# A change to a kernel

A Trainium2 kernel in Tile. Each change is traced through the code before it is run; then its result is given, and at the end why.

## The inputs

From the reference program:

~~~python
kernel_name = 'mk_conv_preact_d2_conv_nhwc384_e00607'
def setup_inputs(seed: int = 0):
    np.random.seed(seed)
    _w = jnp.asarray
    def _rec_inputs():
        import jax
        import jax.numpy as jnp
        _gk = jax.random.key(seed)
        x = -0.000357 + 1 * jax.random.normal(jax.random.fold_in(_gk, 1), (16, 56, 56, 384), jnp.float32)
        return x
    x = _rec_inputs()
    def _L0_conv_setup():
        import math
        import jax, jax.numpy as jnp
        import numpy as np
        WINDOW = 7
        N_HEAD = 12
        DIM_HEAD = 32
        DIM = 384
        SHIFT = True
        BATCH, H, W = (16, 56, 56)
        def _create_mask(ws, d, upper_lower, left_right):
            m = np.zeros((ws * ws, ws * ws), dtype=np.float32)
            if upper_lower:
                m[-d * ws:, :-d * ws] = 1
                m[:-d * ws, -d * ws:] = 1
            if left_right:
                m = m.reshape(ws, ws, ws, ws)
                m[:, -d:, :, :-d] = float('-inf')
                m[:, :-d, :, -d:] = float('-inf')
                m = m.reshape(ws * ws, ws * ws)
            return m
        _D = WINDOW // 2
        UL_MASK = jnp.asarray(_create_mask(WINDOW, _D, True, False) > 0)
        LR_MASK = jnp.asarray(_create_mask(WINDOW, _D, False, True) > 0)
        def _pos_index():
            idx = np.stack(np.meshgrid(np.arange(WINDOW), np.arange(WINDOW), indexing='ij'), -1).reshape(-1, 2)
            dist = idx[None, :, :] - idx[:, None, :] + (WINDOW - 1)
            return jnp.asarray(dist[..., 0] * (2 * WINDOW - 1) + dist[..., 1])
        POS = _pos_index()
        key = jax.random.key(seed)
        k1, k2, k3, k4, k5 = jax.random.split(key, 5)
        scale = 1.0 / math.sqrt(DIM)
        return {'x': jax.random.normal(k1, (BATCH, H, W, DIM), dtype=jnp.float32), 'w_qkv': jax.random.normal(k2, (3 * N_HEAD * DIM_HEAD, DIM), dtype=jnp.float32) * scale, 'w_out': jax.random.normal(k3, (DIM, N_HEAD * DIM_HEAD), dtype=jnp.float32) * scale, 'b_out': jax.random.normal(k4, (DIM,), dtype=jnp.float32) * 0.01, 'rel_pos_table': jax.random.normal(k5, ((2 * WINDOW - 1) ** 2, N_HEAD), dtype=jnp.float32) * 0.02}
    _L0_conv_all = _L0_conv_setup()
    _L0_conv_in = {k: v for k, v in _L0_conv_all.items() if k in ('w_qkv', 'w_out', 'b_out', 'rel_pos_table', )}
    del _L0_conv_all
    def _L1_conv_setup():
        import jax, jax.numpy as jnp
        import numpy as np
        from jax import lax
        key = jax.random.key(seed)
        k1, k2 = jax.random.split(key)
        x = jax.random.normal(k1, (16, 112, 112, 384), dtype=jnp.float32)
        w = jax.random.normal(k2, (3, 3, 384, 1), dtype=jnp.float32)
        return {'x': x, 'w': w}
    _L1_conv_all = _L1_conv_setup()
    _L1_conv_in = {k: v for k, v in _L1_conv_all.items() if k in ('w', )}
    del _L1_conv_all
    return {
        "x": x,
        "L0_conv_w_qkv": _L0_conv_in["w_qkv"],
        "L0_conv_w_out": _L0_conv_in["w_out"],
        "L0_conv_b_out": _L0_conv_in["b_out"],
        "L0_conv_rel_pos_table": _L0_conv_in["rel_pos_table"],
        "L1_conv_w": _L1_conv_in["w"],
    }
~~~

## The kernel

This version passes the check below.

~~~python
import math
from contextlib import ExitStack
import concourse.bass as bass
import concourse.tile as tile
from concourse import mybir
from concourse.masks import make_identity
from concourse._compat import with_exitstack
F32 = mybir.dt.float32
AF = mybir.ActivationFunctionType
ALU = mybir.AluOpType
AX = mybir.AxisListType
WIN = 7
SHIFT = WIN // 2
GROUPS = 32
EPS = 1e-5
NEG = -1.0e30
def group_blocks(nch, gsize, P=128):
    n = nch // P
    return [
        (k, m)
        for m in range(n)
        for k in range(n)
        if (k * P) // gsize <= ((m + 1) * P - 1) // gsize and (m * P) // gsize <= ((k + 1) * P - 1) // gsize
    ]
@with_exitstack
def kernel_body(
    ctx: ExitStack,
    tc: tile.TileContext,
    x: bass.AP,
    w_qkv: bass.AP,
    w_out: bass.AP,
    b_out: bass.AP,
    rel_table: bass.AP,
    w_dw: bass.AP,
    gmat: bass.AP,
    wmask: bass.AP,
    out: bass.AP,
):
    nc = tc.nc
    P = 128
    B, H, W, C = x.shape
    NH = rel_table.shape[1]
    D = C // NH
    NC = C // P
    HPC = P // D
    T = WIN * WIN
    NS = H // WIN
    NW = W // WIN
    ST = WIN * W
    UW = 4
    UPS = NW // UW
    NU = NS * UPS
    HT = 64
    BR = 14
    NB = H // BR
    R = W + SHIFT
    LT = 2 * W
    NL = -(-ST // LT)
    QT = HT + T
    OT = 2 * W
    LG = 2
    QSCALE = 1.0 / math.sqrt(D)
    REL = 2 * WIN - 1
    GS = C // GROUPS
    const = ctx.enter_context(tc.tile_pool(name="const", bufs=1))
    dram = ctx.enter_context(tc.tile_pool(name="dram", bufs=3, space=bass.MemoryType.DRAM))
    xpool = ctx.enter_context(tc.tile_pool(name="x", bufs=11))
    io = ctx.enter_context(tc.tile_pool(name="io", bufs=3))
    two = ctx.enter_context(tc.tile_pool(name="two", bufs=2))
    vpool = ctx.enter_context(tc.tile_pool(name="v", bufs=6))
    ptpool = ctx.enter_context(tc.tile_pool(name="pt", bufs=4))
    bpool = ctx.enter_context(tc.tile_pool(name="xb", bufs=2))
    opool = ctx.enter_context(tc.tile_pool(name="o", bufs=5))
    ypool = ctx.enter_context(tc.tile_pool(name="y", bufs=2))
    hpool = ctx.enter_context(tc.tile_pool(name="hp", bufs=2))
    small = ctx.enter_context(tc.tile_pool(name="small", bufs=2))
    ps_s = ctx.enter_context(tc.tile_pool(name="ps_s", bufs=1, space=bass.MemoryType.PSUM))
    ps = ctx.enter_context(tc.tile_pool(name="ps", bufs=4, space=bass.MemoryType.PSUM))
    def bank(name):
        return ps.tile([P, 512], F32, tag="mm", name=name)
    ident = const.tile([P, P], F32, tag="ident", name="ident")
    make_identity(nc, ident)
    bo_sb = const.tile([P, NC], F32, tag="bo", name="bo_sb")
    for c in range(NC):
        nc.scalar.dma_start(bo_sb[:, c : c + 1], b_out[c * P : (c + 1) * P].unsqueeze(1))
    power = const.tile([P, 1], F32, tag="power", name="power")
    nc.gpsimd.memset(power, -0.5)
    wq_t = const.tile([P, NC, 3 * C], F32, tag="wq", name="wq_t")
    wo_t = const.tile([P, NC, C], F32, tag="wo", name="wo_t")
    dw_t = const.tile([P, NC, 9], F32, tag="dw", name="dw_t")
    bias = const.tile([P, 2, NH, 2, T], F32, tag="bias", name="bias")
    xn = const.tile([P, NC, NW, HT], F32, tag="xn", name="xn")
    qk = const.tile([P, 2 * NC, ST + HT - T], F32, tag="qk", name="qk")
    nc.gpsimd.memset(xn, 0.0)
    nc.gpsimd.memset(qk[:, :, ST:], 0.0)
    xls = [const.tile([P, NL, C], F32, tag=f"xl{n}", name=f"xl{n}") for n in range(2)]
    for xl in xls:
        nc.gpsimd.memset(xl[:, NL - 1, :], 0.0)
    es = [const.tile([P, NH, 2, HT], F32, tag=f"e{n}", name=f"e{n}") for n in range(2)]
    for e in es:
        nc.gpsimd.memset(e, 0.0)
    def load_weights():
        for dst, src in ((wq_t, w_qkv), (wo_t, w_out)):
            for r in range(src.shape[0] // P):
                wl = io.tile([P, LG, C], F32, tag="io", name="wl")
                nc.scalar.dma_start(wl[:, 0, :], src[r * P : (r + 1) * P, :])
                pw = bank("pw")
                for c in range(NC):
                    nc.tensor.transpose(pw[:, c * P : (c + 1) * P], wl[:, 0, c * P : (c + 1) * P], ident)
                nc.vector.tensor_copy(
                    dst[:, :, r * P : (r + 1) * P], pw[:, : NC * P].rearrange("p (c q) -> p c q", c=NC)
                )
    def load_depthwise():
        wl = [io.tile([P, LG, C], F32, tag="io", name=f"dwl{n}")[:9, 0, :] for n in range(3)]
        nc.scalar.dma_start(wl[0], w_dw.rearrange("a b c o -> (a b) (c o)"))
        nc.vector.tensor_scalar(wl[1], wl[0], -1.0, 1.0, ALU.max, ALU.min)
        nc.vector.tensor_scalar(wl[0], wl[1], 0.0, None, ALU.is_gt)
        nc.vector.tensor_scalar(wl[2], wl[1], 0.0, None, ALU.is_lt)
        nc.vector.tensor_tensor(wl[0], wl[0], wl[2], ALU.subtract)
        nc.vector.tensor_tensor(wl[0], wl[0], wl[1], ALU.subtract)
        nc.vector.tensor_tensor(wl[0], wl[0], wl[1], ALU.add)
        pw = bank("pdw")
        for c in range(NC):
            nc.tensor.transpose(pw[:, c * 9 : (c + 1) * 9], wl[0][:, c * P : (c + 1) * P], ident[:9, :9])
        nc.vector.tensor_copy(dw_t, pw[:, : NC * 9].rearrange("p (c t) -> p c t", c=NC))
    def load_bias():
        rel = io.tile([P, LG * C], F32, tag="io", name="rel")[:, : T * NH]
        nc.gpsimd.memset(rel, 0.0)
        flat = rel.rearrange("q (a n) -> q a n", a=WIN)
        for q in range(T):
            qr, qc = divmod(q, WIN)
            first = (WIN - 1 - qr) * REL + (WIN - 1 - qc)
            row = rel_table[first : first + 1, :]
            src = bass.AP(
                tensor=row.tensor,
                offset=row.offset,
                ap=[[NH, 1], [REL * NH, WIN], [1, WIN * NH]],
            )
            (nc.gpsimd if q % 2 else nc.scalar).dma_start(flat[q : q + 1], src)
        nc.gpsimd.dma_start(flat[HT : HT + T], flat[0:T])
        mask = io.tile([P, LG * C], F32, tag="io", name="mask")[:, : 2 * T].rearrange("q (v k) -> q v k", v=2)
        nc.gpsimd.memset(mask, 0.0)
        for w in range(2):
            nc.gpsimd.dma_start(mask[w * HT : w * HT + T], wmask[0:T, :, 0:T])
        rel_n = rel.rearrange("q (k j i) -> q i j k", j=NC, i=HPC)
        for v in range(2):
            for w in range(2):
                for i in range(HPC):
                    nc.vector.tensor_tensor(
                        bias[:, v, i * NC : (i + 1) * NC, w, :],
                        rel_n[:, i],
                        mask[:, v].unsqueeze(1).to_broadcast([P, NC, T]),
                        ALU.add,
                    )
    stats, coefs, parts = {}, {}, {}
    def norm_gather(key):
        st = stats.pop(key)
        name = "%d_%d" % key
        mv = small.tile([P, NC, 2], F32, tag="mv", name=f"mv{name}")
        for c in range(NC):
            nc.vector.bn_aggr(mv[:, c, :], st[:, c].rearrange("p s k -> p (s k)"))
        if key[0]:
            nc.vector.tensor_tensor(mv[:, :, 0], mv[:, :, 0], bo_sb, ALU.add)
        by_channel = dram.tile([C, 2], F32, tag="mvd", name=f"mvd{name}")
        nc.gpsimd.dma_start(by_channel.rearrange("(c p) k -> p c k", p=P), mv)
        gt = small.tile([GROUPS, GS, 2], F32, tag="gt", name=f"gt{name}")
        nc.gpsimd.dma_start(gt.rearrange("g n k -> g (n k)"), by_channel.rearrange("(g n) k -> g (n k)", n=GS))
        parts[key] = gt
    def norm_scale(key):
        gt = parts.pop(key)
        name = "%d_%d" % key
        g = small.tile([GROUPS, 4], F32, tag="g", name=f"g{name}")
        mean, var, rstd, shift = (g[:, n : n + 1] for n in range(4))
        dev = small.tile([GROUPS, GS], F32, tag="dev", name=f"dev{name}")
        pool = nc.gpsimd
        def fold(x):
            n = GS
            while n > 1:
                half = n // 2
                pool.tensor_tensor(x[:, :half], x[:, :half], x[:, n - half : n], ALU.add)
                n -= half
        pool.tensor_copy(dev, gt[:, :, 0])
        fold(dev)
        pool.tensor_scalar(mean, dev[:, 0:1], 1.0 / GS, None, ALU.mult)
        pool.tensor_tensor(dev, gt[:, :, 0], mean.to_broadcast([GROUPS, GS]), ALU.subtract)
        pool.tensor_tensor(dev, dev, dev, ALU.mult)
        pool.tensor_tensor(dev, dev, gt[:, :, 1], ALU.add)
        fold(dev)
        pool.tensor_scalar(var, dev[:, 0:1], 1.0 / GS, EPS, ALU.mult, ALU.add)
        pool.tensor_tensor(rstd, var, power[:GROUPS], ALU.pow)
        pool.tensor_tensor(shift, mean, rstd, ALU.mult)
        pool.tensor_scalar(shift, shift, -1.0, None, ALU.mult)
        both = small.tile([GROUPS, GS, 2], F32, tag="both", name=f"both{name}")
        pool.tensor_copy(both, g[:, 2:4].unsqueeze(1).to_broadcast([GROUPS, GS, 2]))
        by_channel = dram.tile([C, 2], F32, tag="cod", name=f"cod{name}")
        nc.gpsimd.dma_start(by_channel.rearrange("(g n) k -> g (n k)", n=GS), both.rearrange("g n k -> g (n k)"))
        coef = small.tile([P, NC, 2], F32, tag="coef", name=f"coef{name}", bufs=4)
        nc.gpsimd.dma_start(coef, by_channel.rearrange("(c p) k -> p c k", p=P))
        coefs[key] = coef
    xs = {}
    def fetch(s):
        b, r = divmod(s, NS)
        xl = xls[s % 2]
        first = r * WIN + SHIFT
        for odd in range(2):
            t, end = 0, (WIN + 1 - odd) // 2
            while t < end:
                row = (first + odd + 2 * t) % H
                n = min(end - t, (H - row + 1) // 2)
                rows = x[b, row : row + 2 * n - 1 : 2].rearrange("t w c -> w t c")
                here = xl[odd * W : (odd + 1) * W, t : t + n, :]
                for lo, hi in ((SHIFT, SHIFT + 48), (SHIFT + 48, W), (W, R)):
                    nc.sync.dma_start(here[lo - SHIFT : hi - SHIFT], rows[lo % W : (hi - 1) % W + 1])
                t += n
    def load(s, c):
        b, r = divmod(s, NS)
        if (0, b) not in stats:
            stats[0, b] = small.tile([P, NC, NS, 6], F32, tag="st0", name=f"st0_{b}")
        if c == 0:
            xs[s] = xpool.tile([P, NC, ST], F32, tag="x", name=f"x_{s}")
        pt = bank(f"pl_{s}_{c}")
        for t in range(NL):
            n = min(LT, max(ST - t * LT, HT + 1))
            nc.tensor.transpose(
                pt[:, t * LT : t * LT + n], xls[s % 2][:n, t, c * P : (c + 1) * P], ident[:n, :n]
            )
        nc.scalar.copy(
            xs[s][:, c, :].rearrange("p (w r c) -> p r w c", r=WIN, c=WIN),
            pt[:, :ST].rearrange("p (r w c) -> p r w c", w=NW, c=WIN),
        )
        nc.vector.bn_stats(stats[0, b][:, c, r, :], xs[s][:, c, :])
    vs, ots, pts, ys = {}, {}, {}, {}
    recent = []
    def normalize(s):
        coef = coefs[0, s // NS]
        for c in range(NC):
            nc.scalar.activation(
                xn[:, c, :, :T],
                xs[s][:, c, :].rearrange("p (w t) -> p w t", t=T),
                AF.Identity,
                bias=coef[:, c, 1:2],
                scale=coef[:, c, 0:1],
            )
    def query_key(s, m):
        pq = bank(f"pq_{s}_{m}")
        for c in range(NC):
            nc.tensor.matmul(
                pq[:, :ST].rearrange("p (w t) -> p w t", t=T),
                wq_t[:, c, m * P : (m + 1) * P],
                xn[:, c, :, :T],
                start=(c == 0),
                stop=(c == NC - 1),
            )
        nc.scalar.copy(qk[:, m, :ST], pq[:, :ST])
    def value(s, n):
        pv = bank(f"pv_{s}_{n}")
        for c in range(NC):
            nc.tensor.matmul(
                pv[:, :C],
                xn[:, c, 2 * n : 2 * n + 2].rearrange("p w t -> p (w t)"),
                wq_t[:, c, 2 * C : 3 * C],
                start=(c == 0),
                stop=(c == NC - 1),
            )
        v = vpool.tile([P, C], F32, tag="v", name=f"v_{s}_{n}")
        nc.scalar.copy(v, pv[:, :C])
        vs[UPS * s + n // 2, n % 2] = v
    def softmax(u):
        s, n = divmod(u, UPS)
        pp = ps_s.tile([P, HPC, 512], F32, tag="s", name=f"ps_{u}")
        for j in range(NC):
            for w in range(2):
                for r in range(2):
                    for i in range(HPC):
                        part = slice(i * D, (i + 1) * D)
                        q0 = (n * UW + 2 * r + w) * T
                        k0 = (2 * j + w) * T
                        nc.tensor.matmul(
                            pp[r * HT : (r + 1) * HT, i, k0 : k0 + T],
                            qk[part, j, q0 : q0 + HT],
                            qk[part, NC + j, q0 : q0 + T],
                            start=True,
                            stop=True,
                        )
        n = NC * 2 * T
        t = two.tile([P, HPC * n], F32, tag="t", name=f"t_{u}", bufs=1)
        nc.vector.scalar_tensor_tensor(
            t.rearrange("q (i n) -> q i n", i=HPC),
            pp[:, :, :n],
            QSCALE,
            bias[:, int(s % NS == NS - 1)].rearrange("q (i j) w k -> q i (j w k)", i=HPC),
            ALU.mult,
            ALU.add,
        )
        tr = t.rearrange("q (n k) -> q n k", k=T)
        top = small.tile([P, 2 * NH], F32, tag="top", name=f"top_{u}")
        nc.vector.tensor_reduce(top, tr, AX.X, ALU.max)
        nc.vector.tensor_tensor(tr, tr, top.unsqueeze(2).to_broadcast([P, 2 * NH, T]), ALU.subtract)
        e = es[u % 2].rearrange("q h w k -> q (h w) k")[:, :, :T]
        nc.scalar.activation(e, tr, AF.Exp)
        total = small.tile([P, 2 * NH], F32, tag="total", name=f"total_{u}")
        nc.vector.tensor_reduce(total, e, AX.X, ALU.add)
        inv = small.tile([P, 2 * NH], F32, tag="inv", name=f"inv_{u}")
        nc.vector.reciprocal(inv, total)
        recent[:] = [inv]
        nc.vector.tensor_tensor(e, e, inv.unsqueeze(2).to_broadcast([P, 2 * NH, T]), ALU.mult)
    def transpose(u, j):
        pp = bank(f"pp_{u}_{j}")
        for i in range(HPC):
            nc.tensor.transpose(
                pp[:, i * P : i * P + QT],
                es[u % 2][:QT, i * NC + j].rearrange("q w k -> q (w k)"),
                ident[:QT, :QT],
            )
        pt = ptpool.tile([P, HPC * 2, T], F32, tag="pt", name=f"pt_{u}_{j}")
        nc.scalar.copy(pt, pp.rearrange("k (n q) -> k n q", q=HT)[:, :, :T])
        pts[u, j] = pt
    def attend(u):
        s, n = divmod(u, UPS)
        if n == 0:
            ots[s] = two.tile([P, NC, ST], F32, tag="ot", name=f"ot_{s}")
        po = [bank(f"po_{u}_{w}") for w in range(2)]
        for j in range(NC):
            pt = pts.pop((u, j))
            for r in range(2):
                for i in range(HPC):
                    for w in range(2):
                        h = HPC * j + i
                        keys = slice(w * HT, w * HT + T)
                        nc.tensor.matmul(
                            po[w][i * D : (i + 1) * D, (2 * j + r) * T : (2 * j + r + 1) * T],
                            vs[u, r][keys, h * D : (h + 1) * D],
                            pt[keys, 2 * i + r, :],
                            start=True,
                            stop=True,
                        )
        ot = ots[s][:, :, n * UW * T : (n + 1) * UW * T].rearrange("p j (r w q) -> p j r w q", r=2, w=2)
        for w in range(2):
            nc.scalar.copy(
                ot[:, :, :, w, :], po[w][:, : NC * 2 * T].rearrange("p (j r q) -> p j r q", j=NC, r=2)
            )
    def project(s, m):
        b, r = divmod(s, NS)
        if (1, b) not in stats:
            stats[1, b] = small.tile([P, NC, NS, 6], F32, tag="st1", name=f"st1_{b}")
        if m == 0:
            ys[s] = ypool.tile([P, NC, WIN, R], F32, tag="y", name=f"y_{s}")
        py = bank(f"py_{s}_{m}")
        for c in range(NC):
            nc.tensor.matmul(
                py[:, :ST],
                wo_t[:, c, m * P : (m + 1) * P],
                ots[s][:, c, :],
                start=(c == 0),
                stop=(c == NC - 1),
            )
        view = ys[s][:, m, :, SHIFT:R]
        nc.vector.tensor_tensor(
            view.rearrange("p r (w c) -> p w r c", c=WIN),
            py[:, :ST].rearrange("p (w r c) -> p w r c", r=WIN, c=WIN),
            xs[s][:, m, :].rearrange("p (w r c) -> p w r c", r=WIN, c=WIN),
            ALU.add,
        )
        nc.vector.bn_stats(stats[1, b][:, m, r, :], view)
        if m == NC - 1:
            if b not in mids:
                mids[b] = dram.tile([P, NC, H, R], F32, tag="mid", name=f"mid_{b}")
            del xs[s]
            yt = ys.pop(s)
            nc.gpsimd.tensor_copy(yt[:, :, :, 0:SHIFT], yt[:, :, :, W:R])
            r0 = r * WIN + SHIFT
            n = min(WIN, H - r0)
            nc.gpsimd.dma_start(mids[b][:, :, r0 : r0 + n, :], yt[:, :, 0:n, :])
            if n < WIN:
                nc.gpsimd.dma_start(mids[b][:, :, 0 : WIN - n, :], yt[:, :, n:WIN, :])
    mids, bands, outs, centers = {}, {}, {}, {}
    def center(b):
        coef = coefs[1, b]
        pool = nc.gpsimd
        cen = small.tile([P, NC, 2], F32, tag="cen", name=f"cen_{b}")
        if recent:
            pool.tensor_copy(cen[:, :, 0], recent[-1][:, :NC])
        pool.tensor_tensor(cen[:, :, 0], coef[:, :, 0], bo_sb, ALU.mult)
        pool.tensor_tensor(coef[:, :, 1], coef[:, :, 1], cen[:, :, 0], ALU.add)
        pool.tensor_tensor(cen, coef, dw_t[:, :, 4].unsqueeze(2).to_broadcast([P, NC, 2]), ALU.mult)
        pool.tensor_scalar(cen[:, :, 0], cen[:, :, 0], 1.0, None, ALU.add)
        pool.tensor_tensor(cen[:, :, 1], cen[:, :, 1], bo_sb, ALU.add)
        centers[b] = cen
    def band(b, k, c):
        lo, hi = max(k * BR - 1, 0), min((k + 1) * BR + 1, H)
        at = lo - (k * BR - 1)
        xb = bpool.tile([P, BR + 2, R], F32, tag="xb", name=f"xb_{b}_{k}_{c}")
        rows = xb[:, at : at + hi - lo, :]
        nc.sync.dma_start(rows, mids[b][:, c, lo:hi, :])
        bands[b, k, c] = (xb, rows, at, hi - lo)
    def depthwise(b, k, c):
        coef, cen = coefs[1, b], centers[b]
        xb, rows, at, n = bands.pop((b, k, c))
        hp = hpool.tile([P, BR + 2, W + 2], F32, tag="hp", name=f"hp_{b}_{k}_{c}")
        nc.gpsimd.memset(hp[:, :, 0 : W + 2 : W + 1], 0.0)
        if k == 0:
            nc.gpsimd.memset(hp[:, 0, :], 0.0)
        if k == NB - 1:
            nc.gpsimd.memset(hp[:, BR + 1, :], 0.0)
        nc.scalar.activation(
            hp[:, at : at + n, 1 : W + 1],
            rows[:, :, 0:W],
            AF.Identity,
            bias=coef[:, c, 1:2],
            scale=coef[:, c, 0:1],
        )
        acc = opool.tile([P, BR, W], F32, tag="o", name=f"o_{b}_{k}_{c}")
        nc.scalar.activation(
            acc,
            xb[:, 1 : BR + 1, 0:W],
            AF.Identity,
            bias=cen[:, c, 1:2],
            scale=cen[:, c, 0:1],
        )
        for t in range(9):
            if t == 4:
                continue
            dy, dx = divmod(t, 3)
            nc.vector.scalar_tensor_tensor(
                acc, hp[:, dy : dy + BR, dx : dx + W], dw_t[:, c, t : t + 1], acc, ALU.mult, ALU.add
            )
        outs[b, k, c] = acc
    def store(b, k, g):
        todo = range(g * LG, min((g + 1) * LG, BR * W // OT))
        flat = [outs[b, k, c].rearrange("p h w -> p (h w)") for c in range(NC)]
        xo = io.tile([P, LG, C], F32, tag="io", name=f"xo_{b}_{k}_{g}")
        for n, t in enumerate(todo):
            po = bank(f"px_{b}_{k}_{t}")
            for c in range(NC):
                nc.tensor.transpose(po[:OT, c * P : (c + 1) * P], flat[c][:, t * OT : (t + 1) * OT], ident)
            nc.scalar.copy(xo[:OT, n, :], po[:OT, :C])
        n = len(todo)
        first = k * BR * W + g * LG * OT
        rows = out[b].rearrange("h w c -> (h w) c")[first : first + n * OT, :]
        nc.sync.dma_start(rows.rearrange("(t p) c -> p t c", p=OT), xo[:OT, :n])
    side = {}
    def at(when, f, *args):
        side.setdefault(int(when), []).append((when, f, args))
    def plan_conv(p, first, step):
        at(first, norm_gather, (1, p))
        at(first + 0.7, norm_scale, (1, p))
        at(first + 1.2, center, p)
        for n in range(NB * NC):
            k, c = divmod(n, NC)
            when = first + 1.5 + step * n
            at(max(when - min(step, 1.2), first), band, p, k, c)
            at(when, depthwise, p, k, c)
        for k in range(NB):
            tiles = -(-BR * W // OT // LG)
            for g in range(tiles):
                at(first + 1.5 + step * NC * (k + 1 + 0.7 * g / tiles) + 0.1, store, p, k, g)
    def plan_load(b):
        for r in range(NS):
            when = NU * (b - 1) + max(1.7 + 1.3 * r, 2 * r - 3)
            at(when - 0.7, fetch, b * NS + r)
            for c in range(NC):
                at(when + 0.8 * c / NC, load, b * NS + r, c)
        at(when + 0.7, norm_gather, (0, b))
        at(when + 1.5, norm_scale, (0, b))
    def heavy(u):
        s, half = divmod(u, UPS)
        todo = []
        if half == 0:
            if s + 1 < B * NS:
                todo += [(query_key, (s + 1, m)) for m in range(2 * NC)]
            if s > 0:
                todo += [(project, (s - 1, m)) for m in range(NC if s % NS == 0 else 1)]
        else:
            if s + 1 < B * NS:
                todo += [(value, (s + 1, n)) for n in range(2 * UPS)]
            if s + 2 < B * NS:
                todo += [(normalize, (s + 2,))]
            if s > 0 and s % NS:
                todo += [(project, (s - 1, m)) for m in range(1, NC)]
        return todo
    def run(todo):
        for f, args in todo:
            f(*args)
    with tc.manual_schedule(engines={mybir.EngineType.PE}):
        load_weights()
        load_bias()
        load_depthwise()
        fetch(0)
        for s in range(NS):
            if s + 1 < NS:
                fetch(s + 1)
            for c in range(NC):
                load(s, c)
        norm_gather((0, 0))
        norm_scale((0, 0))
        normalize(0)
        run([(query_key, (0, m)) for m in range(2 * NC)])
        softmax(0)
        run([(value, (0, n)) for n in range(2 * UPS)])
        normalize(1)
        for b in range(1, B):
            plan_load(b)
            plan_conv(b - 1, NU * b + 1, 1.3 if b < B - 1 else 1.1)
        for u in range(B * NU):
            todo = heavy(u)
            light = [(w, f, a) for w, f, a in sorted(side.pop(u, []), key=lambda i: i[0])]
            if u + 1 < B * NU:
                softmax(u + 1)
            slots = len(todo)
            n = 0
            for i, (f, args) in enumerate(todo):
                f(*args)
                if i < NC:
                    transpose(u, i)
                elif i == NC:
                    attend(u)
                while light and light[0][0] - u <= (i + 1) / slots:
                    _, g, a = light.pop(0)
                    g(*a)
            for i in range(len(todo), NC + 1):
                if i < NC:
                    transpose(u, i)
                else:
                    attend(u)
            for _, g, a in light:
                g(*a)
        run([(project, (B * NS - 1, m)) for m in range(NC)])
        recent.clear()
        plan_conv(B - 1, B * NU, 1.0)
        for u in sorted(side):
            for _, g, a in sorted(side[u], key=lambda i: i[0]):
                g(*a)
_INS = ["x", "L0_conv_w_qkv", "L0_conv_w_out", "L0_conv_b_out", "L0_conv_rel_pos_table", "L1_conv_w"]
def kernel(**inputs):
    import numpy as _np
    import concourse.bacc as _bacc
    import concourse.tile as _tile
    from concourse import mybir as _mybir
    from concourse.bass_utils import run_bass_kernel_spmd as _run
    nc = _bacc.Bacc("TRN2", target_bir_lowering=False, num_devices=1)
    given = {name: _np.ascontiguousarray(inputs[name]) for name in _INS}
    C = given["x"].shape[3]
    gs = C // GROUPS
    ch = _np.arange(128)
    given["gmat"] = _np.stack(
        [
            ((k * 128 + ch[:, None]) // gs == (m * 128 + ch[None, :]) // gs) / _np.float32(gs)
            for k, m in group_blocks(C, gs)
        ],
        axis=1,
    ).astype(_np.float32)
    win, tok = _np.divmod(_np.arange(2 * WIN * WIN), WIN * WIN)
    low = tok >= (WIN - SHIFT) * WIN
    other = win[:, None] != win[None, :]
    given["wmask"] = _np.where(
        _np.stack([other, other | (low[:, None] != low[None, :])], axis=1), _np.float32(NEG), _np.float32(0)
    )
    arrays, args = {}, []
    for name, a in given.items():
        arrays[f"in_{name}_dram"] = a
        args.append(nc.dram_tensor(f"in_{name}_dram", a.shape, _mybir.dt.from_np(a.dtype), kind="ExternalInput").ap())
    shape = given["x"].shape
    args.append(nc.dram_tensor("out_0_dram", shape, F32, kind="ExternalOutput").ap())
    with _tile.TileContext(nc) as tc:
        kernel_body(tc, *args)
    r = _run(nc, [arrays], core_ids=[0])
    return r.results[0]["out_0_dram"]
~~~

## The check

Each version is built for the chip and then run in the instruction-level simulator with its race detector on. The run must end, and the outputs must be finite and agree with the reference within bounds. A version can fail by a data race, a semaphore race, a deadlock, NaN or inf, wrong values, a read of memory that it has not written, or a refusal by the build. The simulator fills memory that was never written with NaN and refuses most reads of bytes that still belong to an earlier tile. Tile gives a tile its slot at its first write; tiles of one tag take their slots in the order in which the code first writes them, while other ready work may be reordered; a deadlock over slots is found when the kernel is built.

## Change 1, to the kernel above

~~~diff
--- before.py
+++ after.py
@@ -64,7 +64,7 @@
     GS = C // GROUPS
     const = ctx.enter_context(tc.tile_pool(name="const", bufs=1))
     dram = ctx.enter_context(tc.tile_pool(name="dram", bufs=3, space=bass.MemoryType.DRAM))
-    xpool = ctx.enter_context(tc.tile_pool(name="x", bufs=11))
+    xpool = ctx.enter_context(tc.tile_pool(name="x", bufs=12))
     io = ctx.enter_context(tc.tile_pool(name="io", bufs=3))
     two = ctx.enter_context(tc.tile_pool(name="two", bufs=2))
     vpool = ctx.enter_context(tc.tile_pool(name="v", bufs=6))
@@ -72,7 +72,6 @@
     bpool = ctx.enter_context(tc.tile_pool(name="xb", bufs=2))
     opool = ctx.enter_context(tc.tile_pool(name="o", bufs=5))
     ypool = ctx.enter_context(tc.tile_pool(name="y", bufs=2))
-    hpool = ctx.enter_context(tc.tile_pool(name="hp", bufs=2))
     small = ctx.enter_context(tc.tile_pool(name="small", bufs=2))
     ps_s = ctx.enter_context(tc.tile_pool(name="ps_s", bufs=1, space=bass.MemoryType.PSUM))
     ps = ctx.enter_context(tc.tile_pool(name="ps", bufs=4, space=bass.MemoryType.PSUM))
@@ -81,38 +80,44 @@
     ident = const.tile([P, P], F32, tag="ident", name="ident")
     make_identity(nc, ident)
     bo_sb = const.tile([P, NC], F32, tag="bo", name="bo_sb")
-    for c in range(NC):
-        nc.scalar.dma_start(bo_sb[:, c : c + 1], b_out[c * P : (c + 1) * P].unsqueeze(1))
     power = const.tile([P, 1], F32, tag="power", name="power")
-    nc.gpsimd.memset(power, -0.5)
     wq_t = const.tile([P, NC, 3 * C], F32, tag="wq", name="wq_t")
     wo_t = const.tile([P, NC, C], F32, tag="wo", name="wo_t")
     dw_t = const.tile([P, NC, 9], F32, tag="dw", name="dw_t")
     bias = const.tile([P, 2, NH, 2, T], F32, tag="bias", name="bias")
     xn = const.tile([P, NC, NW, HT], F32, tag="xn", name="xn")
     qk = const.tile([P, 2 * NC, ST + HT - T], F32, tag="qk", name="qk")
-    nc.gpsimd.memset(xn, 0.0)
-    nc.gpsimd.memset(qk[:, :, ST:], 0.0)
     xls = [const.tile([P, NL, C], F32, tag=f"xl{n}", name=f"xl{n}") for n in range(2)]
-    for xl in xls:
-        nc.gpsimd.memset(xl[:, NL - 1, :], 0.0)
     es = [const.tile([P, NH, 2, HT], F32, tag=f"e{n}", name=f"e{n}") for n in range(2)]
-    for e in es:
-        nc.gpsimd.memset(e, 0.0)
-    def load_weights():
-        for dst, src in ((wq_t, w_qkv), (wo_t, w_out)):
-            for r in range(src.shape[0] // P):
-                wl = io.tile([P, LG, C], F32, tag="io", name="wl")
-                nc.scalar.dma_start(wl[:, 0, :], src[r * P : (r + 1) * P, :])
-                pw = bank("pw")
-                for c in range(NC):
-                    nc.tensor.transpose(pw[:, c * P : (c + 1) * P], wl[:, 0, c * P : (c + 1) * P], ident)
-                nc.vector.tensor_copy(
-                    dst[:, :, r * P : (r + 1) * P], pw[:, : NC * P].rearrange("p (c q) -> p c q", c=NC)
-                )
+    hps = [const.tile([P, BR + 2, W + 2], F32, tag=f"hp{n}", name=f"hp{n}") for n in range(2)]
+    def clear():
+        for xl in xls:
+            nc.gpsimd.memset(xl[:, NL - 1, :], 0.0)
+    def clear_more():
+        nc.gpsimd.memset(power, -0.5)
+        for t in (xn, qk[:, :, ST:], *es, *hps):
+            nc.gpsimd.memset(t, 0.0)
+    staged = []
+    def fetch_weights():
+        rows = [w[r * P : (r + 1) * P, :] for w in (w_qkv, w_out) for r in range(w.shape[0] // P)]
+        for n in range(0, len(rows), NC):
+            wl = xpool.tile([P, NC, ST], F32, tag="x", name=f"wl_{n}")
+            for k in range(NC):
+                nc.scalar.dma_start(wl[:, k, :C], rows[n + k])
+            staged.append(wl)
+    def load_weights(n):
+        for k in range(NC):
+            pw = bank(f"pw_{n}_{k}")
+            for c in range(NC):
+                nc.tensor.transpose(pw[:, c * P : (c + 1) * P], staged[n][:, k, c * P : (c + 1) * P], ident)
+            dst, r = (wq_t, NC * n + k) if n < NC else (wo_t, k)
+            copy = nc.scalar.copy if k == 1 else nc.vector.tensor_copy
+            copy(dst[:, :, r * P : (r + 1) * P], pw[:, : NC * P].rearrange("p (c q) -> p c q", c=NC))
     def load_depthwise():
         wl = [io.tile([P, LG, C], F32, tag="io", name=f"dwl{n}")[:9, 0, :] for n in range(3)]
         nc.scalar.dma_start(wl[0], w_dw.rearrange("a b c o -> (a b) (c o)"))
+        for c in range(NC):
+            nc.scalar.dma_start(bo_sb[:, c : c + 1], b_out[c * P : (c + 1) * P].unsqueeze(1))
         nc.vector.tensor_scalar(wl[1], wl[0], -1.0, 1.0, ALU.max, ALU.min)
         nc.vector.tensor_scalar(wl[0], wl[1], 0.0, None, ALU.is_gt)
         nc.vector.tensor_scalar(wl[2], wl[1], 0.0, None, ALU.is_lt)
@@ -123,8 +128,9 @@
         for c in range(NC):
             nc.tensor.transpose(pw[:, c * 9 : (c + 1) * 9], wl[0][:, c * P : (c + 1) * P], ident[:9, :9])
         nc.vector.tensor_copy(dw_t, pw[:, : NC * 9].rearrange("p (c t) -> p c t", c=NC))
+    loaded_bias = []
     def load_bias():
-        rel = io.tile([P, LG * C], F32, tag="io", name="rel")[:, : T * NH]
+        rel = ypool.tile([P, NC, WIN, R], F32, tag="y", name="rel").rearrange("q c h w -> q (c h w)")[:, : T * NH]
         nc.gpsimd.memset(rel, 0.0)
         flat = rel.rearrange("q (a n) -> q a n", a=WIN)
         for q in range(T):
@@ -136,12 +142,16 @@
                 offset=row.offset,
                 ap=[[NH, 1], [REL * NH, WIN], [1, WIN * NH]],
             )
-            (nc.gpsimd if q % 2 else nc.scalar).dma_start(flat[q : q + 1], src)
+            nc.gpsimd.dma_start(flat[q : q + 1], src)
         nc.gpsimd.dma_start(flat[HT : HT + T], flat[0:T])
-        mask = io.tile([P, LG * C], F32, tag="io", name="mask")[:, : 2 * T].rearrange("q (v k) -> q v k", v=2)
+        mask = ypool.tile([P, NC, WIN, R], F32, tag="y", name="mask").rearrange("q c h w -> q (c h w)")[:, : 2 * T]
+        mask = mask.rearrange("q (v k) -> q v k", v=2)
         nc.gpsimd.memset(mask, 0.0)
         for w in range(2):
             nc.gpsimd.dma_start(mask[w * HT : w * HT + T], wmask[0:T, :, 0:T])
+        loaded_bias[:] = [rel, mask]
+    def add_bias():
+        rel, mask = loaded_bias
         rel_n = rel.rearrange("q (k j i) -> q i j k", j=NC, i=HPC)
         for v in range(2):
             for w in range(2):
@@ -153,7 +163,7 @@
                         ALU.add,
                     )
     stats, coefs, parts = {}, {}, {}
-    def norm_gather(key):
+    def norm_gather(key, queue):
         st = stats.pop(key)
         name = "%d_%d" % key
         mv = small.tile([P, NC, 2], F32, tag="mv", name=f"mv{name}")
@@ -162,11 +172,11 @@
         if key[0]:
             nc.vector.tensor_tensor(mv[:, :, 0], mv[:, :, 0], bo_sb, ALU.add)
         by_channel = dram.tile([C, 2], F32, tag="mvd", name=f"mvd{name}")
-        nc.gpsimd.dma_start(by_channel.rearrange("(c p) k -> p c k", p=P), mv)
+        queue.dma_start(by_channel.rearrange("(c p) k -> p c k", p=P), mv)
         gt = small.tile([GROUPS, GS, 2], F32, tag="gt", name=f"gt{name}")
-        nc.gpsimd.dma_start(gt.rearrange("g n k -> g (n k)"), by_channel.rearrange("(g n) k -> g (n k)", n=GS))
+        queue.dma_start(gt.rearrange("g n k -> g (n k)"), by_channel.rearrange("(g n) k -> g (n k)", n=GS))
         parts[key] = gt
-    def norm_scale(key):
+    def norm_scale(key, queue):
         gt = parts.pop(key)
         name = "%d_%d" % key
         g = small.tile([GROUPS, 4], F32, tag="g", name=f"g{name}")
@@ -193,9 +203,9 @@
         both = small.tile([GROUPS, GS, 2], F32, tag="both", name=f"both{name}")
         pool.tensor_copy(both, g[:, 2:4].unsqueeze(1).to_broadcast([GROUPS, GS, 2]))
         by_channel = dram.tile([C, 2], F32, tag="cod", name=f"cod{name}")
-        nc.gpsimd.dma_start(by_channel.rearrange("(g n) k -> g (n k)", n=GS), both.rearrange("g n k -> g (n k)"))
+        queue.dma_start(by_channel.rearrange("(g n) k -> g (n k)", n=GS), both.rearrange("g n k -> g (n k)"))
         coef = small.tile([P, NC, 2], F32, tag="coef", name=f"coef{name}", bufs=4)
-        nc.gpsimd.dma_start(coef, by_channel.rearrange("(c p) k -> p c k", p=P))
+        queue.dma_start(coef, by_channel.rearrange("(c p) k -> p c k", p=P))
         coefs[key] = coef
     xs = {}
     def fetch(s):
@@ -230,7 +240,7 @@
         )
         nc.vector.bn_stats(stats[0, b][:, c, r, :], xs[s][:, c, :])
     vs, ots, pts, ys = {}, {}, {}, {}
-    recent = []
+    shifted = {}
     def normalize(s):
         coef = coefs[0, s // NS]
         for c in range(NC):
@@ -265,7 +275,7 @@
         v = vpool.tile([P, C], F32, tag="v", name=f"v_{s}_{n}")
         nc.scalar.copy(v, pv[:, :C])
         vs[UPS * s + n // 2, n % 2] = v
-    def softmax(u):
+    def scores(u):
         s, n = divmod(u, UPS)
         pp = ps_s.tile([P, HPC, 512], F32, tag="s", name=f"ps_{u}")
         for j in range(NC):
@@ -282,11 +292,10 @@
                             start=True,
                             stop=True,
                         )
-        n = NC * 2 * T
-        t = two.tile([P, HPC * n], F32, tag="t", name=f"t_{u}", bufs=1)
+        t = two.tile([P, HPC * NC * 2 * T], F32, tag="t", name=f"t_{u}", bufs=1)
         nc.vector.scalar_tensor_tensor(
             t.rearrange("q (i n) -> q i n", i=HPC),
-            pp[:, :, :n],
+            pp[:, :, : NC * 2 * T],
             QSCALE,
             bias[:, int(s % NS == NS - 1)].rearrange("q (i j) w k -> q i (j w k)", i=HPC),
             ALU.mult,
@@ -296,13 +305,14 @@
         top = small.tile([P, 2 * NH], F32, tag="top", name=f"top_{u}")
         nc.vector.tensor_reduce(top, tr, AX.X, ALU.max)
         nc.vector.tensor_tensor(tr, tr, top.unsqueeze(2).to_broadcast([P, 2 * NH, T]), ALU.subtract)
+        shifted[u] = tr
+    def softmax(u):
         e = es[u % 2].rearrange("q h w k -> q (h w) k")[:, :, :T]
-        nc.scalar.activation(e, tr, AF.Exp)
+        nc.scalar.activation(e, shifted.pop(u), AF.Exp)
         total = small.tile([P, 2 * NH], F32, tag="total", name=f"total_{u}")
         nc.vector.tensor_reduce(total, e, AX.X, ALU.add)
         inv = small.tile([P, 2 * NH], F32, tag="inv", name=f"inv_{u}")
         nc.vector.reciprocal(inv, total)
-        recent[:] = [inv]
         nc.vector.tensor_tensor(e, e, inv.unsqueeze(2).to_broadcast([P, 2 * NH, T]), ALU.mult)
     def transpose(u, j):
         pp = bank(f"pp_{u}_{j}")
@@ -378,8 +388,6 @@
         coef = coefs[1, b]
         pool = nc.gpsimd
         cen = small.tile([P, NC, 2], F32, tag="cen", name=f"cen_{b}")
-        if recent:
-            pool.tensor_copy(cen[:, :, 0], recent[-1][:, :NC])
         pool.tensor_tensor(cen[:, :, 0], coef[:, :, 0], bo_sb, ALU.mult)
         pool.tensor_tensor(coef[:, :, 1], coef[:, :, 1], cen[:, :, 0], ALU.add)
         pool.tensor_tensor(cen, coef, dw_t[:, :, 4].unsqueeze(2).to_broadcast([P, NC, 2]), ALU.mult)
@@ -393,11 +401,12 @@
         rows = xb[:, at : at + hi - lo, :]
         nc.sync.dma_start(rows, mids[b][:, c, lo:hi, :])
         bands[b, k, c] = (xb, rows, at, hi - lo)
-    def depthwise(b, k, c):
+    count, padded = [0], {}
+    def pad(b, k, c):
         coef, cen = coefs[1, b], centers[b]
         xb, rows, at, n = bands.pop((b, k, c))
-        hp = hpool.tile([P, BR + 2, W + 2], F32, tag="hp", name=f"hp_{b}_{k}_{c}")
-        nc.gpsimd.memset(hp[:, :, 0 : W + 2 : W + 1], 0.0)
+        hp = hps[count[0] % 2]
+        count[0] += 1
         if k == 0:
             nc.gpsimd.memset(hp[:, 0, :], 0.0)
         if k == NB - 1:
@@ -409,22 +418,25 @@
             bias=coef[:, c, 1:2],
             scale=coef[:, c, 0:1],
         )
+        padded[b, k, c] = (hp, xb)
+    def middle(b, k, c):
+        hp, xb = padded[b, k, c]
         acc = opool.tile([P, BR, W], F32, tag="o", name=f"o_{b}_{k}_{c}")
         nc.scalar.activation(
             acc,
             xb[:, 1 : BR + 1, 0:W],
             AF.Identity,
-            bias=cen[:, c, 1:2],
-            scale=cen[:, c, 0:1],
+            bias=centers[b][:, c, 1:2],
+            scale=centers[b][:, c, 0:1],
         )
-        for t in range(9):
-            if t == 4:
-                continue
-            dy, dx = divmod(t, 3)
-            nc.vector.scalar_tensor_tensor(
-                acc, hp[:, dy : dy + BR, dx : dx + W], dw_t[:, c, t : t + 1], acc, ALU.mult, ALU.add
-            )
         outs[b, k, c] = acc
+    def tap(b, k, c, t):
+        dy, dx = divmod(t, 3)
+        acc = outs[b, k, c]
+        hp, _ = padded[b, k, c]
+        nc.vector.scalar_tensor_tensor(
+            acc, hp[:, dy : dy + BR, dx : dx + W], dw_t[:, c, t : t + 1], acc, ALU.mult, ALU.add
+        )
     def store(b, k, g):
         todo = range(g * LG, min((g + 1) * LG, BR * W // OT))
         flat = [outs[b, k, c].rearrange("p h w -> p (h w)") for c in range(NC)]
@@ -441,27 +453,34 @@
     side = {}
     def at(when, f, *args):
         side.setdefault(int(when), []).append((when, f, args))
-    def plan_conv(p, first, step):
-        at(first, norm_gather, (1, p))
-        at(first + 0.7, norm_scale, (1, p))
-        at(first + 1.2, center, p)
+    def plan_conv(p, first, step, lead, queue):
+        at(first, norm_gather, (1, p), queue)
+        at(first + 0.1, norm_scale, (1, p), queue)
+        at(first + 0.2, center, p)
+        first += lead
         for n in range(NB * NC):
             k, c = divmod(n, NC)
-            when = first + 1.5 + step * n
-            at(max(when - min(step, 1.2), first), band, p, k, c)
-            at(when, depthwise, p, k, c)
-        for k in range(NB):
-            tiles = -(-BR * W // OT // LG)
-            for g in range(tiles):
-                at(first + 1.5 + step * NC * (k + 1 + 0.7 * g / tiles) + 0.1, store, p, k, g)
+            when = first + step * n
+            at(when - 1.3 * step, band, p, k, c)
+            at(when - 0.65 * step, pad, p, k, c)
+            at(when - 0.45 * step, middle, p, k, c)
+            for i, t in enumerate((0, 1, 2, 3, 5, 6, 7, 8)):
+                at(when + step * i / 8, tap, p, k, c, t)
+            if c == NC - 1:
+                tiles = -(-BR * W // OT // LG)
+                for g in range(tiles):
+                    at(when + step * (1 + 1.5 * g / tiles), store, p, k, g)
     def plan_load(b):
         for r in range(NS):
-            when = NU * (b - 1) + max(1.7 + 1.3 * r, 2 * r - 3)
-            at(when - 0.7, fetch, b * NS + r)
+            when = NU * (b - 1) + max(1.3 + 1.2 * r, 2 * r - 3.9)
+            if r < 2:
+                at(when - 0.9, fetch, b * NS + r)
             for c in range(NC):
-                at(when + 0.8 * c / NC, load, b * NS + r, c)
-        at(when + 0.7, norm_gather, (0, b))
-        at(when + 1.5, norm_scale, (0, b))
+                at(when + 0.9 * c / NC, load, b * NS + r, c)
+            if r + 2 < NS:
+                at(when + 0.7, fetch, b * NS + r + 2)
+        at(when + 0.8, norm_gather, (0, b), nc.gpsimd)
+        at(when + 0.9, norm_scale, (0, b), nc.gpsimd)
     def heavy(u):
         s, half = divmod(u, UPS)
         todo = []
@@ -481,55 +500,58 @@
     def run(todo):
         for f, args in todo:
             f(*args)
-    with tc.manual_schedule(engines={mybir.EngineType.PE}):
-        load_weights()
+    with tc.manual_schedule():
+        clear()
+        fetch(0)
+        fetch(1)
+        clear_more()
+        fetch_weights()
         load_bias()
-        load_depthwise()
-        fetch(0)
         for s in range(NS):
-            if s + 1 < NS:
-                fetch(s + 1)
             for c in range(NC):
                 load(s, c)
-        norm_gather((0, 0))
-        norm_scale((0, 0))
+            if s + 2 < NS:
+                fetch(s + 2)
+        norm_gather((0, 0), nc.sync)
+        norm_scale((0, 0), nc.sync)
+        for n in range(NC + 1):
+            load_weights(n)
+        load_depthwise()
+        add_bias()
         normalize(0)
         run([(query_key, (0, m)) for m in range(2 * NC)])
-        softmax(0)
+        scores(0)
         run([(value, (0, n)) for n in range(2 * UPS)])
         normalize(1)
+        softmax(0)
         for b in range(1, B):
             plan_load(b)
-            plan_conv(b - 1, NU * b + 1, 1.3 if b < B - 1 else 1.1)
+            plan_conv(b - 1, NU * b + 1, 1.3 if b < B - 1 else 1.1, 3, nc.gpsimd)
         for u in range(B * NU):
             todo = heavy(u)
             light = [(w, f, a) for w, f, a in sorted(side.pop(u, []), key=lambda i: i[0])]
             if u + 1 < B * NU:
-                softmax(u + 1)
-            slots = len(todo)
-            n = 0
-            for i, (f, args) in enumerate(todo):
-                f(*args)
+                scores(u + 1)
+            slots = max(len(todo), NC + 1)
+            for i in range(slots):
+                if i < len(todo):
+                    f, args = todo[i]
+                    f(*args)
                 if i < NC:
                     transpose(u, i)
                 elif i == NC:
+                    if u + 1 < B * NU:
+                        softmax(u + 1)
                     attend(u)
                 while light and light[0][0] - u <= (i + 1) / slots:
                     _, g, a = light.pop(0)
                     g(*a)
-            for i in range(len(todo), NC + 1):
-                if i < NC:
-                    transpose(u, i)
-                else:
-                    attend(u)
             for _, g, a in light:
                 g(*a)
         run([(project, (B * NS - 1, m)) for m in range(NC)])
-        recent.clear()
-        plan_conv(B - 1, B * NU, 1.0)
-        for u in sorted(side):
-            for _, g, a in sorted(side[u], key=lambda i: i[0]):
-                g(*a)
+        plan_conv(B - 1, B * NU, 1.0, 1.3, nc.sync)
+        for _, g, a in sorted((i for u in side for i in side[u]), key=lambda i: i[0]):
+            g(*a)
 _INS = ["x", "L0_conv_w_qkv", "L0_conv_w_out", "L0_conv_b_out", "L0_conv_rel_pos_table", "L1_conv_w"]
 def kernel(**inputs):
     import numpy as _np
~~~

### Trace

1. The hunks, in order:
- `xpool` goes from 11 to 12 buffers.
- `hpool` goes; two const tiles `hps` replace it.
- Memsets move into `clear`/`clear_more`, and the `bo_sb` DMAs move into `load_depthwise`.
- Weights stage in four tiles of tag `x` and are transposed by `load_weights(n)`.
- `rel` and `mask` move from tag `io` to tag `y`, and `add_bias` is split off.
- `norm_gather`/`norm_scale` take a queue.
- `softmax` splits into `scores` and `softmax`, joined by `shifted`; `recent` goes.
- `depthwise` splits into `pad`, `middle`, `tap`.
- `plan_conv`, `plan_load`, the prologue order and the slot loop are rewritten.
- `manual_schedule(engines={PE})` becomes `manual_schedule()`.

2. Sizes: P=128, NC=3, ST=392, NS=8, UPS=2, NU=16, NB=4, BR=14, R=59, NL=4. Space per partition in bytes:
- const: 512+12+4+13824+4608+108+9408+6144+9768+12288+12288+7424 = 76388.
- x 12·4704=56448; io 9216; two 9408+4704; v 9216; pt 6272; xb 7552; o 15680; y 9912.
- small about 3584.

The sum is 208380, plus some 200 for padding. The Trainium skill's SBUF page gives about 208 KiB usable, 212992. It fits with over 4 KB left. PSUM: `ps_s` 4 banks and `ps` 4 banks, unchanged.

3. With every engine now in code order, does any tile's first write precede, in code, the last access of the tile whose slot it needs? If each such need points backward, no cycle can form. The tags follow one by one.

4. Tag `x`. `rows` has 9+3=12 entries, so `range(0, 12, 3)` gives four tiles; x_0..x_7 bring it to exactly 12 before `load_weights`. x_8..x_11 take the staged slots, released in the prologue. x_12 is loaded at `max(1.3 + 1.2 * r, 2 * r - 3.9)` = 6.1 with r=4 and needs x_0, last read by `project(0, 2)` at u=3. r=5: 7.3 against u=5; r=6: 8.5 against u=7; r=7: 10.1 against u=9. In general the release is at 16(b-1)+2r-5 at the latest, always before. Closed by those numbers.

5. Staged contents: DMA fills `wl[:, k, :C]`, 384 of 392 columns; the transpose reads `c * P : (c + 1) * P` up to 384. n=0..2 go to `wq_t` rows 3n+k up to 8, n=3 to `wo_t` rows 0..2. All are read after they are written, and the ScalarE copy for k=1 reads fp32 PSUM into SBUF, which is legal.

6. `xls`. `fetch(s+2)` must follow `load(s, 2)`. Prologue: three loads, then `fetch(s + 2)`. Steady: load c=2 at when+0.6, fetch at when+0.7, and the load of r+2 at least 2.4 later. New batch: fetches at 0.4 and 1.6, long after the previous batch's r=6 and r=7. The transpose of t=3 reads partitions 0..64, and 56..64 come only from the memset of `xl[:, NL - 1, :]`; `clear()` precedes `fetch(0)`, and no fetch writes odd partitions at t=3. Closed.

7. Does anything read a moved constant before it is written? `power` is written in `clear_more`, before `norm_scale`. `xn`, `qk[:, :, ST:]` and `es` are zeroed before `normalize(0)`, `scores(0)` and `softmax(0)`. `bo_sb` and `dw_t` are loaded before the main loop, and `norm_gather((0, 0))` skips `bo_sb` since key[0]=0. `bias` comes from `add_bias()`, ahead of `scores(0)`. None is early.

8. Tag `y`, 2 buffers: `rel` needs 588 and `mask` 98 of 1239 columns, and both are memset over those columns first. `add_bias` is their last reader; `ys[0]` is first written at u=2.

9. `scores`/`softmax`. `t` has one buffer: `scores(u+1)` needs t_u released by `softmax(u)`, which ran at i=3 of iteration u-1, or in the prologue for u=0. `slots = max(len(todo), NC + 1)` guarantees i=3 even at u=254, where todo has one entry. `scores(2s+1)` reads `qk` before `query_key(s+1)` overwrites it. `softmax(u+1)` writes `es[(u+1)%2]`, last read by the transposes of u-1. `value(1..)` at odd u writes four v tiles before `attend(u)`, with two still live: six of six, so it fits.

10. Normalisation: r=7 loads end at 10.7, gather 10.9, scale 11.0; `normalize(8b)` runs at 16(b-1)+13. `coef` has 4 buffers: (1,1) at u=33 needs (0,0), last used at 11; (1,2) at 49 needs (1,0), last used about 33.5. The sync queue now carries the first and last norms; these are plain fp32 copies, and Tile orders the DRAM write and read as before.

11. `hps`, shared across bands with no pool, is the most fragile. `pad` n overwrites what the taps of n-2 read: last tap at n-1.125 steps, pad at n-0.65. Across images, p's count is 12, so parity holds: next n=0 pads at 16b+19.155 into hp0, whose n=10 taps end at 18.14; n=1 pads at 20.455 against n=11 ending at 19.44. Into p=14: 243.285 against 242.14, and 244.385 against 243.44. Into p=15: 256.65 against 255.96, and 257.65 against 257.06. No pad in code comes too soon.

12. Are the borders of `hp` stale? Columns 0 and 57 are zeroed once and the activation writes only `1 : W + 1`. k=0 writes rows 1..15 with row 0 cleared; k=3 writes 0..14 with row 15 cleared; middle bands write all 16. The values match the old tile.

13. `xb`, 2 buffers: band n at n-1.3, `middle` n-2 at n-2.45. Tag `o`, 5 buffers: the last store of band k is at 3k+4.125 steps, while `middle` 3k+5 comes at 3k+4.55. Across images: n=2 at 22.015 against 21.06; p=14 at 245.705 against 245.06; p=15 at 258.85 against 258.44. All backward. Store g=0 comes at one step, after the last tap at 0.875.

14. The tail: leftovers of p=14 and all of p=15 are sorted by time together. Band 0 of p=15 falls at 256.0, perhaps just below by rounding, but it reads only `mids`, complete after the final `project` run. Center at 256.2 precedes pad at 256.65.

15. `recent` fed only a copy that `center` overwrote, so its removal changes no value. `io` now holds three dwl tiles, then `xo` in order. `mid` is far from reuse.

16. The riskiest new accesses are the const `hps` reuse across images and the `o` slots at the last transition; both close by the times in steps 11 and 13. Every slot need points backward, and every first read has a writer. What remains is how the builder takes `manual_schedule()` without arguments, which is not printed. The forecast is a pass.

Verdict before the run: it passes the check (chance of passing: 87 in 100).

### Result

The version passed the check. It also gave the right result on a Trainium2 chip.

## Why change 1 passed

A near version deadlocked:

~~~text
DeadlockException: Deadlock detected!
Tile dwl1_520 (needed by I-526, InstTensorScalarPtr from kernel.py::121) is waiting for a slot of tag 'io' of pool 'io' (bufs=3); all of that tag's slots are held by dwl0_519, mask_203, rel_151.
If the tiles on a line above must be live at the same time, raise bufs= for their tag or give some of them another tag.
  line 585, in kernel: with _tile.TileContext(nc) as tc:
~~~

From that version to this one:

~~~diff
--- before.py
+++ after.py
@@ -131,5 +131,5 @@
     loaded_bias = []
     def load_bias():
-        rel = io.tile([P, LG * C], F32, tag="io", name="rel")[:, : T * NH]
+        rel = ypool.tile([P, NC, WIN, R], F32, tag="y", name="rel").rearrange("q c h w -> q (c h w)")[:, : T * NH]
         nc.gpsimd.memset(rel, 0.0)
         flat = rel.rearrange("q (a n) -> q a n", a=WIN)
@@ -145,5 +145,6 @@
             nc.gpsimd.dma_start(flat[q : q + 1], src)
         nc.gpsimd.dma_start(flat[HT : HT + T], flat[0:T])
-        mask = io.tile([P, LG * C], F32, tag="io", name="mask")[:, : 2 * T].rearrange("q (v k) -> q v k", v=2)
+        mask = ypool.tile([P, NC, WIN, R], F32, tag="y", name="mask").rearrange("q c h w -> q (c h w)")[:, : 2 * T]
+        mask = mask.rearrange("q (v k) -> q v k", v=2)
         nc.gpsimd.memset(mask, 0.0)
         for w in range(2):
~~~

The place that the message points to is the prologue's order: `load_bias()` creates `rel` and `mask`, `load_depthwise()` follows, and only then does `add_bias()` read them for the last time.

In the near version both took tag `io`, with 3 buffers. `dwl0` took the third, so the first write of `dwl1`, `nc.vector.tensor_scalar(wl[1], wl[0], ...)`, had no slot. The release of `rel` and `mask` depends on the adds in `add_bias`, which stand later in the code than that write. The message names exactly this: `dwl1_520` waits, and `dwl0_519`, `mask_203`, `rel_151` hold all slots.

This version takes both from `ypool`, tag `y`, 2 buffers. The three `dwl` tiles then have `io` to themselves. The next user of `y` is `ys[0]`, first written by `project(0, 0)` at u=2, long after `add_bias()`, so that need points backward.

The kernel before the change also put `rel` and `mask` in `io`. There `load_bias` did the adds itself, before `load_depthwise` was called, and `manual_schedule(engines={PE})` did not hold VectorE to code order. Splitting off `add_bias`, moving it behind `load_depthwise` and putting every engine in code order with `manual_schedule()` removed both.

The deciding rule comes from the message and the code: where `manual_schedule()` keeps an engine in code order, a tile's first write on it must not need a slot whose last reader comes later on that engine.

The trace in hindsight. Step 8 decided it, naming `add_bias` as the "last reader" of both tiles and `ys[0]` at u=2 as the next user; with step 15's three `dwl` tiles in `io`, it closes the near version's fault, though step 16 ranks `hps` and `o` as riskier. The recount confirms 208380 bytes, the 16(b-1)+2r-5 bound on the release, and the `hps` and `o` times. Step 3 rests on a guess that every engine keeps code order, as step 16 admits, and step 2's "some 200 for padding" is given without a count. The pass settles that the space fits and that the builder accepts `manual_schedule()`.

To carry over. Under `manual_schedule()`, when a load is split from its last reader and other tiles are allocated in between, count that tag's slots over the gap: every first write there must find a slot that is not freed only by a later instruction on its own engine.
